# A change to a kernel

A Trainium2 kernel in Tile for eight cores. Each change is traced through the code before it is run; then its result is given, and at the end why.

## The inputs

From the reference program:

~~~python
kernel_name = 'mk_seq_postln_d1_jaxref_r8_4a5c0c'
_drawn_inputs = setup_float32
def setup_float32(seed: int=0):
    np.random.seed(seed)
    _w = jnp.asarray
    def _L0_attn_setup():
        import jax, jax.numpy as jnp
        import numpy as np
        B, T, C, NF = (8, 256, 128, 64)
        EPS = 1e-06
        def mmnorm(x):
            return x / (jnp.max(jnp.abs(x), axis=-1, keepdims=True) + EPS)
        def _scanner(y, x, freq_W, freq_b, out_W, out_b):
            z = jnp.concatenate([y, x], axis=-1)
            f = z @ freq_W + freq_b
            z = jnp.concatenate([jnp.sin(f), jnp.cos(f)], -1) @ out_W + out_b
            return mmnorm(z)
        key = jax.random.key(0)
        ks = jax.random.split(key, 8)
        def w(k, shape, fan_in):
            return jax.random.normal(k, shape, jnp.float32) * (1.0 / np.sqrt(fan_in))
        return {'x': jax.random.normal(ks[0], (B, T, C), jnp.float32), 'attn_W': w(ks[1], (C, 2 * C), C), 'attn_b': jnp.zeros((2 * C,), jnp.float32), 'freq_W': w(ks[2], (2 * C, NF), 2 * C), 'freq_b': jnp.zeros((NF,), jnp.float32), 'out_W': w(ks[3], (2 * NF, C), 2 * NF), 'out_b': jnp.zeros((C,), jnp.float32), 'proj_W': w(ks[4], (C, C), C), 'proj_b': jnp.zeros((C,), jnp.float32), 'identity': jax.random.uniform(ks[5], (C,), jnp.float32)}
    _L0_attn_in = _L0_attn_setup()
    def _L0_ffn_setup():
        import jax, jax.numpy as jnp
        import numpy as np
        TOP_K = 2
        key = jax.random.key(0)
        k1, k2, k3, k4 = jax.random.split(key, 4)
        B, S, H, I, E = (2, 256, 128, 512, 8)
        return {'hidden_states': jax.random.normal(k1, (B, S, H), jnp.float32), 'gate_w': jax.random.normal(k2, (E, H), jnp.float32) * 0.02, 'gate_up_proj': jax.random.normal(k3, (E, 2 * I, H), jnp.float32) * 0.02, 'down_proj': jax.random.normal(k4, (E, H, I), jnp.float32) * 0.02}
    _L0_ffn_in = _L0_ffn_setup()
    _d = {'L0_attn_x': _L0_attn_in['x'], 'L0_attn_attn_W': _L0_attn_in['attn_W'], 'L0_attn_attn_b': _L0_attn_in['attn_b'], 'L0_attn_freq_W': _L0_attn_in['freq_W'], 'L0_attn_freq_b': _L0_attn_in['freq_b'], 'L0_attn_out_W': _L0_attn_in['out_W'], 'L0_attn_out_b': _L0_attn_in['out_b'], 'L0_attn_proj_W': _L0_attn_in['proj_W'], 'L0_attn_proj_b': _L0_attn_in['proj_b'], 'L0_attn_identity': _L0_attn_in['identity'], 'L0_ffn_gate_w': _L0_ffn_in['gate_w'], 'L0_ffn_gate_up_proj': _L0_ffn_in['gate_up_proj'], 'L0_ffn_down_proj': _L0_ffn_in['down_proj']}
    _x0 = _d['L0_attn_x']
    _d['L0_attn_x'] = jax.random.normal(jax.random.fold_in(jax.random.key(0), 1), (8, 512, 128), dtype=_x0.dtype)
    del _x0
    return _d
def setup_float32(seed=0):
    import zlib
    import numpy as np
    out = dict(_drawn_inputs(seed))
    spreads = {'L0_attn_attn_b': (0.0, 0.1),
     'L0_attn_freq_b': (0.0, 0.1),
     'L0_attn_out_b': (0.0, 0.1),
     'L0_attn_proj_b': (0.0, 0.1)}
    factors = {'L0_ffn_gate_w': 7.786, 'L0_ffn_gate_up_proj': 6.804, 'L0_ffn_down_proj': 6.815}
    for name, (base, spread) in spreads.items():
        noise = np.random.default_rng([zlib.crc32(name.encode()), seed]).standard_normal(out[name].shape)
        drawn = base * np.exp(spread * noise) if base else spread * noise
        out[name] = jnp.asarray(drawn.astype(out[name].dtype))
    for name, factor in factors.items():
        out[name] = (out[name] * factor).astype(out[name].dtype)
    return out
def setup_inputs():
    return {k: jnp.asarray(v).astype(jnp.bfloat16) for k, v in setup_float32(0).items()}
~~~

## The kernel

This version passes the check below. Parts that the changes do not touch are left out, as marked.

~~~python
import math
from contextlib import ExitStack
import concourse.bass as bass
import concourse.tile as tile
from concourse import masks, mybir
from concourse.libnrt import (
    PhysicalAddress,
    get_dma_mask_from_physical,
    logical_to_physical_core_id,
)
A = mybir.AluOpType
F = mybir.ActivationFunctionType
DT = mybir.dt
X = mybir.AxisListType.X
INV2PI = 1.0 / (2.0 * math.pi)
TWO_PI = 6.2831845
MAGIC = 12582912.0
SHIFT = 192.0
EPS_MM = 1e-6
EPS_LN = 1e-5
C = 128
T = 512
NCH = 4
E = 8
P = 128
HINTS = {
# ... lines 27 to 118 left out
    "ve_0@act": (9, 0), "ve_1@act": (-44, 0), "ve_2@act": (30, 0), "ve_3@act": (-25, 180), "wT@pool": (28, 0),
    "wd@dve": (-32, 0), "wm_0_0@dve": (-48, -30), "wm_0_1@dve": (41, -60), "wm_1_0@dve": (12, 0),
    "wm_1_1@dve": (-12, 0), "wm_2_0@dve": (20, 0), "wm_2_1@dve": (-37, 0), "wz@dve": (-25, 0),
    "x1T_0@act": (-30, -30), "x1T_1@act": (-31, 0), "x1T_2@act": (35, 0), "x1T_3@act": (48, -90), "x1_0@dve": (31, 0),
    "x1_1@act": (19, 120), "x1_2@dve": (-22, 0), "x1_3@act": (50, 0), "xT_0@dve": (6, 120), "xT_1@dve": (12, -120),
# ... lines 124 to 134 left out
    "z_0_0": (-15, 0), "z_0_1": (51, 0), "z_0_2": (-44, 0), "z_0_3": (-39, 0), "z_8_0": (-30, 0), "z_8_1": (15, -60),
    "z_8_2": (-18, 0), "z_8_3": (-17, 0), "z_x_0": (-37, -60), "z_x_1": (3, -30), "z_x_2": (17, 0), "z_x_3": (-3, 0),
    "zb_0_0": (4, -90), "zb_0_1": (-31, 0), "zb_0_2": (-15, -30), "zb_0_3": (-15, 0), "zb_8_0": (16, -60),
    "zb_8_1": (84, 0), "zb_8_2": (-24, -120), "zb_8_3": (1, 0), "zb_x_0": (1, 0), "zb_x_2": (-1, 0),
    "zl0@dve": (30, 0), "zl_0@dve": (36, 0), "zl_1@dve": (18, 0),
}
def kind(eng, r, w, alloc, mode):
    if eng.startswith("dma") or not w:
        return None
    ty, *ix = w[0]
    if ty in ("f", "kk", "sc", "zu", "m", "me", "r", "u", "dg") and len(ix) == 2:
        k, c = ix
        if ty == "f":
            ty = "fb" if alloc else "K" if r[0][0] == "kk" else "fs" if r[0][-1] == c else "fp"
        if ty == "zu":
            ty = "zb" if alloc else "z"
        return f"{ty}_{k if mode or k in (0, 8) else 'x'}_{c}"
    return "_".join(map(str, w[0])) + ("a" if alloc else "") + "@" + eng
class Order:
    LAT = {
# ... lines 155 to 157 left out
        "pool": {"pe": 75, "dve": 72, "act": 72, "pool": 75},
    }
    def __init__(self, bufs):
        self.ops, self.bufs = [], bufs
        self.writer, self.readers = {}, {}
    def add(self, eng, occ, prio, fn, r=(), w=(), alloc=None, lag=0, post=0):
        dp, dl = HINTS.get(kind(eng, r, w, alloc, 0), (0, 0))
        prio, lag = prio + dp, max(0, lag + dl)
        o = dict(eng=eng, occ=occ, prio=prio, fn=fn, deps=set(), alloc=[alloc] if alloc else [], i=len(self.ops),
                 toks=set(r) | set(w), lag=lag, post=post, start=None)
        for t in r:
            if t in self.writer:
                o["deps"].add(self.writer[t])
        for t in w:
            if t in self.writer:
                o["deps"].add(self.writer[t])
            o["deps"].update(self.readers.get(t, ()))
        for t in r:
            self.readers.setdefault(t, []).append(o["i"])
        for t in w:
            self.writer[t] = o["i"]
            self.readers[t] = []
        o["deps"].discard(o["i"])
        self.ops.append(o)
    def end(self, d, eng):
        d = self.ops[d]
        return d["start"] + d["occ"] + self.LAT.get(d["eng"], {}).get(eng, 0) + d["post"]
    def run(self):
        users = {}
        for o in self.ops:
            for t in o["toks"]:
                users.setdefault(t, []).append(o["i"])
        held = {p: [] for p in self.bufs}
        free = {}
# ... lines 192 to 224 left out
    def issue(self):
        for o in self.order:
            o["fn"]()
def input_shard_spec():
    ax = ("core_a", "core_b", "hbm")
    return {
        "L0_attn_x": (ax, None, None),
        "L0_ffn_gate_up_proj": (ax, None, None),
        "L0_ffn_down_proj": (ax, None, None),
    }
def kernel(tc, ins, outs):
    nc = tc.nc
    f32, f16, bf16 = DT.float32, DT.float16, DT.bfloat16
    out = outs[0]
    x_d = ins["L0_attn_x"]
    PE = nc.tensor
# ... lines 241 to 248 left out
    ):
        S = Order({"A": 3, "B": 3, "C": 2, "s": 6, "hh": 6})
        t = {}
        def load(eng, key, dst, src, arrival):
            eng.dma_start(out=dst, in_=src)
            S.add("dma_" + key, arrival, 0, lambda: None, w=[("in", key)])
        x_tok = cst.tile([P, NCH, C], bf16, name="x_tok")
        xv = x_d[0].rearrange("(c p) d -> p c d", p=P)
        aW = cst.tile([P, 2 * C], bf16, name="aW")
        oW = cst.tile([P, C], bf16, name="oW")
        fW = cst.tile([P, 2, 64], bf16, name="fW")
        ab = cst.tile([P, 2], bf16, name="ab")
        zcol = cst.tile([P, 2], bf16, name="zcol")
        fbrow = cst.tile([1, 64], bf16, name="fbrow")
        gup_n = cst.tile([P, 2, 4 * C], bf16, name="gup_n")
        dn_n = cst.tile([P, 4 * P], bf16, name="dn_n")
        pW = cst.tile([P, C], bf16, name="pW")
        pbc = cst.tile([P, 1], bf16, name="pbc")
        gw = cst.tile([E, C], bf16, name="gw")
        load(nc.sync, "x0", x_tok[:, 0:2], xv[:, 0:2], 2500)
        load(nc.scalar, "aW", aW[:], ins["L0_attn_attn_W"][:, :], 2900)
        load(nc.sync, "fW", fW[:], ins["L0_attn_freq_W"][:, :].rearrange("(a p) f -> p a f", p=P), 3100)
        load(nc.scalar, "oW", oW[:], ins["L0_attn_out_W"][:, :], 3400)
        load(nc.sync, "x1", x_tok[:, 2:4], xv[:, 2:4], 3800)
        load(nc.sync, "fb", fbrow[:], ins["L0_attn_freq_b"][:].unsqueeze(0), 4300)
        load(
            nc.sync, "gup", gup_n[:],
            ins["L0_ffn_gate_up_proj"][0].rearrange("(s p j) h -> p s (j h)", s=2, p=P), 6500,
        )
        load(nc.sync, "dn", dn_n[:], ins["L0_ffn_down_proj"][0], 7500)
        load(nc.sync, "pW", pW[:], ins["L0_attn_proj_W"][:, :], 8200)
        load(nc.sync, "pb", pbc[:], ins["L0_attn_proj_b"][:].unsqueeze(1), 8800)
        load(nc.sync, "gw", gw[:], ins["L0_ffn_gate_w"][:, :], 9400)
        def psum(key, pool, shape, dtype=f32):
            p, tag = {"A": (pA, "zu"), "B": (pB, "f"), "C": (pC, "c")}[pool]
            t[key] = p.tile(shape, dtype, name="_".join(map(str, key)), tag=tag)
            return t[key]
        def sb(key, shape, dtype=f32, tag=None, pool=None):
            t[key] = (pool or fp).tile(shape, dtype, name="_".join(map(str, key)), tag=tag or str(key[0]))
            return t[key]
        MM = lambda n: n * 0.515
        id16 = cst.tile([P, P], f16, name="id16")
        idb = cst.tile([P, P], bf16, name="idb")
        nid16 = cst.tile([P, P], f16, name="nid16")
        nidb = cst.tile([P, P], bf16, name="nidb")
        jc = cst.tile([P, P], f16, name="jc")
        nhalf = cst.tile([P, 1], f32, name="nhalf")
        warm = cst.tile([P, 1], f32, name="warm")
        one0 = cst.tile([P, P], f16, name="one0")
        fones = cst.tile([P, 2 * P], f16, name="fones")
        zl = cst.tile([P, P], f16, name="zl")
        brow = cst.tile([P, 256], f16, name="brow")
        fbl = cst.tile([P, 2, 64], f16, name="fbl")
        recv = [cst.tile([P, E - 1, 2, C], bf16, name=f"recv{h}") for h in range(2)]
        wT = cst.tile([P, E, 12, P], bf16, name="wT")
        wd = cst.tile([P, 2, 2, 64], f16, name="wd")
        abf = cst.tile([P, 2], f32, name="abf")
        xT = cst.tile([P, T], bf16, name="xT")
        qT = cst.tile([P, T], f16, name="qT")
        fbf = cst.tile([1, 2, 64], f32, name="fbf")
        oWT = cst.tile([P, P], f16, name="oWT")
        rzu = cst.tile([P, 256], f16, name="rzu")
        vT = cst.tile([P, T], f32, name="vT")
        xpb = cst.tile([P, NCH, C + 1], f16, name="xpb")
        gwT = cst.tile([P, E], bf16, name="gwT")
        wmine = cst.tile([P, 12, P], bf16, name="wmine")
        V = nc.vector
        def dve(occ, fn, r=(), w=(), prio=-100, **k):
            S.add("dve", occ, prio, fn, r=r, w=w, **k)
        with tc.manual_schedule(engines={mybir.EngineType.Pool}):
            masks.make_identity(nc, id16[:])
            load(nc.gpsimd, "id", zcol[:, 1:2], ins["L0_attn_identity"][:].unsqueeze(1), 3000)
            load(nc.gpsimd, "ob", zcol[:, 0:1], ins["L0_attn_out_b"][:].unsqueeze(1), 3500)
            load(nc.gpsimd, "ab", ab[:], ins["L0_attn_attn_b"][:].rearrange("(a p) -> p a", p=P), 3900)
            for h in range(2):
                nc.gpsimd.memset(recv[h][:], 0.0)
        S.add("pool", 600, -100, lambda: None, w=[("id",)], post=100)
        S.add("pool", 4700, -100, lambda: None, r=[("id",)], w=[("recv",)])
        dve(10, lambda: V.memset(nhalf[:], -0.5), w=[("nhalf",)])
        S.add("act", 1400, -100, lambda: nc.scalar.activation(warm[:], nhalf[:], F.Silu), r=[("nhalf",)])
        dve(74, lambda: V.memset(one0[:], 0.0), w=[("o0",)])
        dve(141, lambda: V.memset(fbl[:], 0.0), w=[("fbl0",)])
        dve(141, lambda: V.memset(fbl[96:97], SHIFT), r=[("fbl0",)], w=[("fbl96",)])
        dve(74, lambda: V.memset(zl[:], 0.0), w=[("zl0",)])
        dve(141, lambda: V.memset(brow[:], 0.0), w=[("brow0",)])
        dve(141, lambda: V.memset(fones[:], 0.0), w=[("fo0",)])
        for i, (row, sl) in enumerate(((0, slice(0, 256)), (32, slice(0, 256)), (64, slice(0, P)), (96, slice(0, 256)))):
            dve(200, lambda row=row, sl=sl: V.memset(fones[row : row + 1, sl], 1.0), r=[("fo0",)], w=[("fones", i)])
        fones_r = [("fones", i) for i in range(4)]
        dve(141, lambda: V.memset(one0[0:1, :], 1.0), r=[("o0",)], w=[("one0",)])
        dve(102, lambda: V.tensor_copy(out=idb[:], in_=id16[:]), r=[("id",)], w=[("idb",)])
        dve(102, lambda: V.tensor_scalar(out=nid16[:], in0=id16[:], scalar1=-1.0, scalar2=None, op0=A.mult), r=[("id",)], w=[("nid",)])
        dve(102, lambda: V.tensor_copy(out=nidb[:], in_=nid16[:]), r=[("nid",)], w=[("nidb",)], prio=-40)
        dve(102, lambda: V.tensor_scalar(out=jc[:], in0=id16[:], scalar1=-1.0 / C, scalar2=None, op0=A.add), r=[("id",)], w=[("jc",)], prio=-30)
        dve(10, lambda: V.memset(xpb[:, :, C : C + 1], math.sqrt(EPS_LN * C)), w=[("xr1",)], prio=-30)
        dve(240, lambda: V.tensor_scalar(
            out=wd[:], in0=fW[:].unsqueeze(2).broadcast_to([P, 2, 2, 64]), scalar1=INV2PI, scalar2=None, op0=A.mult),
            r=[("in", "fW")], w=[("wd",)])
        wabf = wd[:, :, 0, :]
        dve(70, lambda: V.tensor_copy(out=zl[:, 64:65], in_=zcol[:, 1:2]), r=[("in", "id"), ("zl0",)], w=[("zl", 1)])
        dve(70, lambda: V.tensor_copy(out=zl[:, 0:1], in_=zcol[:, 0:1]), r=[("in", "ob"), ("zl0",)], w=[("zl", 0)])
        dve(70, lambda: V.tensor_copy(out=abf[:], in_=ab[:]), r=[("in", "ab")], w=[("abf",)])
        for h in range(2):
            dve(102, lambda h=h: V.tensor_scalar(
                out=fbf[:, h, :], in0=fbrow[:], scalar1=INV2PI, scalar2=0.25 * h, op0=A.mult, op1=A.add),
                r=[("in", "fb")], w=[("fbf", h)])
        dve(135, lambda: V.tensor_copy(out=fbl[0:1], in_=fbf[:]), r=[("fbf", 0), ("fbf", 1), ("fbl0",)], w=[("fblh",)])
        dve(202, lambda: V.tensor_sub(out=fbl[32:33], in0=fbf[:], in1=fbl[0:1]), r=[("fblh",)], w=[("fbll",)])
        def b_pe():
            b = psum(("b",), "A", [P, 256])
            PE.matmul(b[:, 0:C], zl[:], wabf, start=True, stop=True, skip_group_check=True)
            PE.matmul(b[:, C : 2 * C], zl[:], id16[:], start=False, stop=True, skip_group_check=True)
        S.add("pe", 220, -100, b_pe, r=[("zl", 0), ("zl", 1), ("wd",), ("id",)], w=[("b",)], alloc=("A", ("b",)))
        dve(198, lambda: V.tensor_copy(
            out=fbl[64:65], in_=t["b",][64:65, 0:64].unsqueeze(1).broadcast_to([1, 2, 64])), r=[("b",), ("fbl0",)], w=[("fbli",)])
        S.add("act", 158, -100, lambda: nc.scalar.copy(out=brow[0:1, 0:C], in_=t["b",][0:1, C : 2 * C]), r=[("b",), ("brow0",), ("fbli",)], w=[("brow", 0)])
        S.add("act", 158, -100, lambda: nc.scalar.copy(out=brow[0:1, C : 2 * C], in_=t["b",][0:1, 0:C]), r=[("b",), ("brow0",), ("fbli",)], w=[("brow", 1)])
        brow_r = [("brow", 0), ("brow", 1), ("one0",)]
        fblf = fbl[:].rearrange("p a f -> p (a f)")
        fbl_r = [("fblh",), ("fbll",), ("fbli",), ("fbl96",)] + fones_r
        def xT_pe(h):
            ps = psum(("xp_", h), "C", [P, 256], bf16)
            for c in range(2):
                PE.transpose(ps[:, c * P : (c + 1) * P], x_tok[:, h * 2 + c, :], idb[:])
        def q_pe(h):
            PE.matmul(psum(("q", h), "B", [P, 256])[:], aW[:, 0:C], xT[:, h * 256 : h * 256 + 256], start=True, stop=True)
        for h in range(2):
            hs = slice(h * 256, h * 256 + 256)
            S.add("pe", 214, -100 + h, lambda h=h: xT_pe(h), r=[("in", f"x{h}"), ("idb",)], w=[("xp_", h)], alloc=("C", ("xp_", h)))
            S.add("dve", 331, -100 + h, lambda h=h, hs=hs: V.tensor_copy(out=xT[:, hs], in_=t["xp_", h][:]), r=[("xp_", h)], w=[("xT", h)])
            S.add("pe", 213, -100 + h, lambda h=h: q_pe(h), r=[("xT", h), ("in", "aW")], w=[("q", h)], alloc=("B", ("q", h)))
            S.add("act", 358, -100 + h, lambda h=h, hs=hs: nc.scalar.activation(qT[:, hs], t["q", h][:], F.Identity, bias=abf[:, 0:1]),
                  r=[("q", h), ("abf",)], w=[("qT", h)])
        wz = cst.tile([P, P], f16, name="wz")
        dve(74, lambda: V.memset(wz[:], 0.0), w=[("wz",)], prio=-300)
        def filler(i, n, pool="C"):
            ps = psum(("fill", i), pool, [P, P])
            for _ in range(n):
                PE.matmul(ps[:], wz[:], wz[:], start=True, stop=True, skip_group_check=True)
        for i in range(17):
            S.add("pe", 214, 900 + i, lambda i=i: filler(i, 2), r=[("wz",)], w=[("fill", i)], alloc=("C", ("fill", i)))
        S.add("pe", 107, -80, lambda: PE.transpose(psum(("oWp",), "C", [P, P], bf16)[:], oW[:], idb[:]), r=[("in", "oW"), ("idb",)], w=[("oWp",)], alloc=("C", ("oWp",)))
        S.add("act", 158, -80, lambda: nc.scalar.copy(out=oWT[:], in_=t["oWp",][:]), r=[("oWp",)], w=[("oWT",)])
        dve(102, lambda: V.tensor_copy(out=rzu[:, 0:C], in_=oW[:]), r=[("in", "oW")], w=[("rzu", 0)], prio=-80)
        S.add("pe", 107, -80, lambda: PE.matmul(psum(("mp",), "C", [P, P])[:], oWT[:], wabf, start=True, stop=True), r=[("oWT",), ("wd",)], w=[("mp",)], alloc=("C", ("mp",)))
        S.add("act", 158, -80, lambda: nc.scalar.copy(out=rzu[:, C:256], in_=t["mp",][:]), r=[("mp",)], w=[("rzu", 1)])
        rzu_r = [("rzu", 0), ("rzu", 1)]
        def phys(arm, r):
            return logical_to_physical_core_id(arm.logical - arm.logical % 8 + r, arm.node_id_4, trn_type="TRN2")
# ... lines 398 to 404 left out
        def w_pe(g):
            ps = psum(("tw", g), "C", [P, 4, P], bf16 if g < 2 else f32)
            for j in range(4):
                if g < 2:
                    PE.transpose(ps[:, j, :], gup_n[:, g, j * C : (j + 1) * C], idb[:])
                else:
                    PE.matmul(
                        ps[:, j, :], dn_n[:].rearrange("p (i j) -> p j i", j=4)[:, j, :], jc[:],
                        start=(j == 0), stop=True, skip_group_check=True,
                    )
        def w_act(g, h):
            V.tensor_copy(
                out=wmine[:, g * 4 + 2 * h : g * 4 + 2 * h + 2].rearrange("p j i -> p (j i)"),
                in_=t["tw", g][:, 2 * h : 2 * h + 2].rearrange("p j i -> p (j i)"),
            )
# ... lines 420 to 439 left out
        def v_pe(h):
            v_ps = psum(("v_ps", h), "C", [P, 256])
            PE.matmul(v_ps[:], aW[:, C : 2 * C], xT[:, h * 256 : h * 256 + 256], start=True, stop=True)
        def x_pe(h):
            xp = psum(("xp", h), "C", [P, 2, C])
            for c in range(2):
                PE.matmul(xp[:, c], xT[:, (2 * h + c) * P : (2 * h + c + 1) * P], jc[:], start=(c == 0), stop=False, skip_group_check=True)
                PE.matmul(xp[:, c], pbm[:], jc[:], start=False, stop=True, skip_group_check=True)
        pbm = cst.tile([P, P], f16, name="pbm")
        pbf = cst.tile([P, 1], f32, name="pbf")
        pWT = cst.tile([P, C], f16, name="pWT")
        pWc = cst.tile([P, C], f16, name="pWc")
        def pbm_dve():
            nc.vector.tensor_copy(out=pbf[:], in_=pbc[:])
            nc.vector.tensor_scalar(out=pbm[:], in0=id16[:], scalar1=0.0, scalar2=pbf[:], op0=A.mult, op1=A.add)
        def p1_pe():
            PE.transpose(psum(("p1",), "C", [P, C], bf16)[:], pW[:], idb[:])
        def p2_pe():
            PE.matmul(psum(("p2",), "C", [P, C])[:], pWT[:], jc[:], start=True, stop=True)
        def g_pe():
            PE.transpose(psum(("gwp",), "C", [P, E], bf16)[:], gw[:], idb[0:E, 0:E])
# ... lines 461 to 476 left out
        wa2 = wd[:, 0].rearrange("p h f -> p (h f)")
        wb2 = wd[:, 1].rearrange("p h f -> p (h f)")
# ... lines 479 to 481 left out
        rot = lambda k, i: t["dg", k, i]
        def f_bias(k, c, n):
            f = psum(("f", k, c), "B", [P, P])
            w = min(n, P)
            rhs = fones[:, P - w : 2 * P - w] if c * P < n else fones[:, P : 2 * P]
            PE.matmul(f[:], fblf, rhs, start=True, stop=False, skip_group_check=True)
        def f_mm(k, c, lo, hi, lhsT, rhs):
            PE.matmul(t["f", k, c][:, lo:hi], lhsT(), rhs(), start=False, stop=False, skip_group_check=True)
        def f_sub(k, c):
            neg = nid16 if k == 0 else nidb
            PE.matmul(t["f", k, c][:], neg[:], t["kk", k, c][:], start=False, stop=True, skip_group_check=True)
        def round_f(k, c):
            if k == 0:
                kk = sb(("kk", k, c), [P, P], f16, f"kf{c}", stp)
                nc.vector.tensor_scalar(
                    out=kk[:], in0=t["f", k, c][:], scalar1=MAGIC, scalar2=MAGIC, op0=A.add, op1=A.subtract
                )
            else:
                nc.scalar.copy(out=sb(("kk", k, c), [P, P], bf16, f"kk{c}", stp)[:], in_=t["f", k, c][:])
        def a_sin(k, c):
            sc = sb(("sc", k, c), [P, P], f16, f"sc{c}", stp)
            nc.scalar.activation(sc[:], t["f", k, c][:], F.Sin, scale=TWO_PI)
        def z_bias(k, c, w):
            zu = psum(("zu", k, c), "A", [P, 256])
            PE.matmul(zu[:, 0:w], one0[:], brow[:, 0:w], start=True, stop=False, skip_group_check=True)
        def z_mm(k, c, w):
            PE.matmul(t["zu", k, c][:, 0:w], t["sc", k, c][:], rzu[:, 0:w], start=False, stop=True, skip_group_check=True)
        def d_max(k, c):
            m = sb(("m", k, c), [P, 1], f32, f"m{c}", stp)
            nc.vector.tensor_reduce(
                out=m[:], in_=t["zu", k, c][:, 0:C], axis=X, op=A.max, apply_absolute_value=True
            )
        def d_me(k, c):
            me = sb(("me", k, c), [P, 1], f32, f"me{c}", stp)
            nc.vector.tensor_scalar(out=me[:], in0=t["m", k, c][:], scalar1=EPS_MM, scalar2=None, op0=A.add)
        def d_r(k, c):
            nc.vector.reciprocal(sb(("r", k, c), [P, 1], f32, f"r{c}", stp)[:], t["me", k, c][:])
        def a_u(k, c):
            u = sb(("u", k, c), [P, 2, 2, 64], f16, f"u{c}", stp)
            uin = t["zu", k, c][:, C:256].rearrange("p (a f) -> p a f", a=2).unsqueeze(2).broadcast_to([P, 2, 2, 64])
            nc.scalar.copy(out=u[:], in_=uin)
        def d_dg(k, c):
            dg = sb(("dg", k, c), [P, P], f16, f"dg{c}", stp)
            nc.vector.tensor_scalar(out=dg[:], in0=id16[:], scalar1=t["r", k, c][:], scalar2=None, op0=A.mult)
        O = dict(fb=14, fm=-5, kk=-24, K=-6, sin=8, zb=-25, z=0, max=20, me=29, r=1, u=-13, dg=-24)
        G = dict(fb=0, zb=100, max=60, u=150, dg=30)
        for k, n in enumerate(steps):
            last = k == len(steps) - 1
            for c in range(NCH):
                pr = 3 * k + c
                f = ("f", k, c)
                S.add("pe", 66, pr + O["fb"], lambda k=k, c=c, n=n: f_bias(k, c, n), r=fbl_r, w=[f], alloc=("B", f), lag=G["fb"])
                mms = []
                cs = lambda i: slice(i * P, (i + 1) * P)
                if k == 0:
                    lo = 1 if c == 0 else 0
                    mms.append((0, P, lambda: wb2, lambda c=c: qT[:, cs(c)], [("qT", c // 2), ("wd",)]))
                    mms.append((lo, P, lambda: wa2, lambda c=c, lo=lo: qT[:, c * P + lo - 1 : c * P + P - 1], [("qT", c // 2), ("qT", max(c - 1, 0) // 2), ("wd",)]))
                else:
                    j = k - 1
                    src = lambda i: [("u", j, i), ("dg", j, i)]
                    if n < P:
                        if c > 0:
                            mms.append((0, n, lambda j=j, c=c: ua(j, c - 1), lambda j=j, c=c, n=n: rot(j, c - 1)[:, P - n : P], src(c - 1)))
                        mms.append((n, P, lambda j=j, c=c: ua(j, c), lambda j=j, c=c, n=n: rot(j, c)[:, 0 : P - n], src(c)))
                    elif c >= n // P:
                        i = c - n // P
                        mms.append((0, P, lambda j=j, i=i: ua(j, i), lambda j=j, i=i: rot(j, i)[:], src(i)))
                    mms.append((0, P, lambda j=j, c=c: ub(j, c), lambda j=j, c=c: rot(j, c)[:], src(c)))
                for lo, hi, l, r_, rd in mms:
                    S.add("pe", MM(hi - lo), pr + O["fm"], lambda k=k, c=c, a=(lo, hi, l, r_): f_mm(k, c, *a), r=rd, w=[f])
                if k == 0:
                    S.add("dve", 198, pr + O["kk"], lambda k=k, c=c: round_f(k, c), r=[f], w=[("kk", k, c)])
                else:
                    S.add("act", 158, pr + O["kk"], lambda k=k, c=c: round_f(k, c), r=[f], w=[("kk", k, c)])
                S.add("pe", 66, pr + O["K"], lambda k=k, c=c: f_sub(k, c), r=[("kk", k, c), ("nid",), ("nidb",)], w=[f])
                S.add("act", 158, pr + O["sin"], lambda k=k, c=c: a_sin(k, c), r=[f], w=[("sc", k, c)])
                w = C if last else 256
                zu = ("zu", k, c)
                S.add("pe", MM(w), pr + O["zb"], lambda k=k, c=c, w=w: z_bias(k, c, w), r=brow_r + ([("kk", k, c)] if last else []), w=[zu], alloc=("A", zu), lag=0 if last else G["zb"])
                S.add("pe", MM(w), pr + O["z"], lambda k=k, c=c, w=w: z_mm(k, c, w), r=[("sc", k, c)] + rzu_r, w=[zu])
                S.add("dve", 198, pr + O["max"], lambda k=k, c=c: d_max(k, c), r=[zu], w=[("m", k, c)], lag=G["max"])
                S.add("dve", 69, pr + O["me"], lambda k=k, c=c: d_me(k, c), r=[("m", k, c)], w=[("me", k, c)])
                if not last:
                    S.add("dve", 75, pr + O["r"], lambda k=k, c=c: d_r(k, c), r=[("me", k, c)], w=[("r", k, c)])
                    S.add("act", 264, pr + O["u"], lambda k=k, c=c: a_u(k, c), r=[zu, ("m", k, c)], w=[("u", k, c)], lag=G["u"])
                    S.add("dve", 163, pr + O["dg"], lambda k=k, c=c: d_dg(k, c), r=[("r", k, c)], w=[("dg", k, c)], lag=G["dg"])
        L = len(steps) - 1
        x1T = cst.tile([P, T], f16, name="x1T")
        def a_sq(key, src):
            v = sb(("ve",) + key, [P, 1], f32, "ve")
            j = sb(("jk",) + key, [P, C + 1], bf16, "jk")
            nc.scalar.activation(j[:], src, F.Square, scale=1.0 / math.sqrt(C), accum_out=v[:])
        def g_pow(key):
            nc.gpsimd.tensor_tensor(sb(("rs",) + key, [P, 1], f32, "rs")[:], t[("ve",) + key][:], nhalf[:], A.pow)
        def d_scale(key, dst, src):
            nc.vector.tensor_scalar(out=dst, in0=src, scalar1=t[("rs",) + key][:], scalar2=None, op0=A.mult)
        def zT_bias(c):
            PE.matmul(psum(("zT", c), "C", [P, P])[:], brow[:, 0:C], one0[:], start=True, stop=False)
        def zT_mm(c):
            PE.matmul(t["zT", c][:], rzu[:, 0:C], t["sc", L, c][:], start=False, stop=True)
        def d_y(c):
            nc.vector.tensor_tensor(
                out=sb(("yT", c), [P, P], f16)[:], in0=t["zT", c][:], in1=vT[:, c * P : (c + 1) * P], op=A.mult
            )
        def h_mm(c):
            h = psum(("h", c), "B", [P, C + 1])
            PE.matmul(h[:], t["dgm", c][:], xpb[:, c], start=True, stop=False, skip_group_check=True)
            PE.matmul(h[:, 0:C], t["yT", c][:], pWc[:], start=False, stop=True, skip_group_check=True)
        def d_dgm(c):
            nc.vector.tensor_scalar(
                out=sb(("dgm", c), [P, P], f16)[:], in0=id16[:], scalar1=t["me", L, c][:], scalar2=None, op0=A.mult)
        def x_T(c):
            PE.transpose(psum(("xt", c), "A", [P, P], f16)[:], t["x1", c][:], id16[:])
# ... lines 596 to 616 left out
        def l_mm(h, b):
            tv = x1T[:, h * 256 : h * 256 + 256].rearrange("k (p b) -> k b p", b=2)[:, b, :]
            lx = psum(("lx", h, b), "C", [P, E + C])
            PE.matmul(lx[:, 0:E], tv, gwT[:], start=True, stop=True, skip_group_check=True)
            PE.matmul(lx[:, E : E + C], tv, jc[:], start=False, stop=True, skip_group_check=True)
        def d_m8(h, b):
            m8 = sb(("m8", h, b), [P, 8])
            nc.vector.max(out=m8[:], in_=lxs[h, b][:, 0:E])
        def d_ns(h, b):
            m8 = t["m8", h, b]
            nc.vector.tensor_scalar(
                out=sb(("ns", h, b), [P, 1])[:], in0=m8[:, 0:1], scalar1=m8[:, 1:2], scalar2=-0.5, op0=A.add, op1=A.mult
            )
        def a_th(h, b):
            nc.scalar.activation(sb(("th", h, b), [P, E])[:], lxs[h, b][:, 0:E], F.Tanh, bias=t["ns", h, b][:])
        def a_lx(h, b):
            w = lxs[h, b] = cst.tile([P, E + C + 1], f32, name=f"lxs{h}{b}")
            nc.scalar.copy(out=w[:, 0 : E + C], in_=t["lx", h, b][:])
            accs[h, b] = w[:, E : E + C]
            nc.gpsimd.memset(w[:, E + C : E + C + 1], math.sqrt(EPS_LN * C))
        def d_sg(h, b):
            nc.vector.tensor_scalar(out=sb(("sg", h, b), [P, E])[:], in0=t["th", h, b][:], scalar1=0.5, scalar2=0.5, op0=A.mult, op1=A.add)
        def d_ce(h, b):
            ces[h, b] = cst.tile([P, E], f32, name=f"ce{h}{b}")
            nc.vector.scalar_tensor_tensor(
                out=ces[h, b][:], in0=lxs[h, b][:, 0:E], scalar=t["m8", h, b][:, 1:2], in1=t["sg", h, b][:], op0=A.is_ge, op1=A.mult
            )
# ... lines 644 to 654 left out
        HT = T // 2
        def up_mm(h, e, jj, s):
            tk = slice(h * HT, (h + 1) * HT)
            ps = psum(("gu"[s], h, e, jj), "AB"[s], [P, 2, HT])
            for j2 in range(2):
                PE.matmul(ps[:, j2, :], wT[:, e, s * 4 + jj * 2 + j2, :], x1T[:, tk], start=(j2 == 0), stop=True, skip_group_check=True)
        def a_silu(h, e, jj):
            nc.scalar.activation(sb(("s", h, e, jj), [P, 2, HT], bf16)[:], t["g", h, e, jj][:], F.Silu)
        def d_hh(h, e, jj):
            nc.vector.tensor_tensor(
                out=sb(("hh", h, e, jj), [P, 2, HT], bf16)[:], in0=t["u", h, e, jj][:], in1=t["s", h, e, jj][:], op=A.mult
            )
        def down(h, e, jj):
            if jj == 0:
                psum(("y", h, e), "C", [P, 2, C])
            y, hh = t["y", h, e], t["hh", h, e, jj]
            for j2 in range(2):
                for b in range(2):
                    PE.matmul(
                        y[:, b], hh[:, j2].rearrange("k (p b) -> k b p", b=2)[:, b, :],
                        wT[:, e, 8 + jj * 2 + j2, :],
                        start=(jj == 0 and j2 == 0 and b == 0), stop=(jj == 1 and j2 == 1), skip_group_check=True,
                    )
        def d_acc(h, e, b):
            acc, ce = accs[h, b], ces[h, b]
            nc.vector.scalar_tensor_tensor(
                out=acc[:], in0=t["y", h, e][:, b], scalar=ce[:, e : e + 1], in1=acc, op0=A.mult, op1=A.add
            )
        def a_t(h, e, b):
            nc.scalar.activation(sb(("t", h, e, b), [P, C])[:], t["y", h, e][:, b], F.Copy, scale=ces[h, b][:, e : e + 1])
        def g_acc(h, e, b):
            nc.gpsimd.tensor_tensor(accs[h, b], accs[h, b], t["t", h, e, b][:], A.add)
        o_sb = [cst.tile([P, 2, C], bf16, name=f"o_sb{h}") for h in range(2)]
        def send(h):
            for arm in tc.SwitchCoreId([mybir.EngineType.Pool], n=256):
# ... lines 690 to 692 left out
                if rank == 0:
# ... lines 694 to 696 left out
                    cc.wait_inc(hsem[h], total, acquire=[recv[h][:]])
                else:
                    cc.remote_dma(
                        recv[h][:, rank - 1], o_sb[h][:], remote_sem=hsem[h], pid=pa.pnc, routing_id=pa.rid,
                        dma_engine_mask=get_dma_mask_from_physical(int(arm) % 128, root),
                    )
            ov = out[:, h * HT : (h + 1) * HT, :].rearrange("r (p b) d -> p r b d", b=2)
            nc.sync.dma_start(out=ov[:, 0], in_=o_sb[h][:])
            nc.sync.dma_start(out=ov[:, 1:8], in_=recv[h][:])
        ve2 = [cst.tile([P, 2], f32, name=f"ve2{h}") for h in range(2)]
        rs2 = [cst.tile([P, 2], f32, name=f"rs2{h}") for h in range(2)]
        nhalf2 = cst.tile([P, 2], f32, name="nhalf2")
        dve(10, lambda: V.memset(nhalf2[:], -0.5), w=[("nhalf2",)], prio=-30)
        def a_sq2(h, b):
            j = sb(("jk", "b", h, b), [P, C + 1], bf16, "jk")
            nc.scalar.activation(j[:], lxs[h, b][:, E:], F.Square, scale=1.0 / math.sqrt(C), accum_out=ve2[h][:, b : b + 1])
        def g_pow2(h):
            nc.gpsimd.tensor_tensor(rs2[h][:], ve2[h][:], nhalf2[:], A.pow)
        for h in range(2):
            for e in range(E):
                for jj in range(2):
                    pr = 200 + (h * E + e) * 10 + jj * 4
                    xr_ = [("x1T", 2 * h), ("x1T", 2 * h + 1), ("wT",)]
                    for s in range(2):
                        S.add("pe", 264, pr, lambda a=(h, e, jj, s): up_mm(*a), r=xr_, w=[("gu"[s], h, e, jj)], alloc=("AB"[s], ("gu"[s], h, e, jj)))
                    S.add("act", 478, pr, lambda a=(h, e, jj): a_silu(*a), r=[("g", h, e, jj)], w=[("s", h, e, jj)], alloc=("s", ("s", h, e, jj)))
                    S.add("dve", 602, pr, lambda a=(h, e, jj): d_hh(*a), r=[("u", h, e, jj), ("s", h, e, jj)], w=[("hh", h, e, jj)], alloc=("hh", ("hh", h, e, jj)))
                    y = ("y", h, e)
                    S.add("pe", 264, pr, lambda a=(h, e, jj): down(*a), r=[("hh", h, e, jj)], w=[y], alloc=("C", y) if jj == 0 else None)
                for b in range(2):
                    acc, ce = ("acc", h, b), ("ce", h, b)
                    if (b == 0 and e % 2 == 0) or e == E - 1:
                        S.add("dve", 263, pr, lambda a=(h, e, b): d_acc(*a), r=[y, ce], w=[acc])
                    else:
                        S.add("act", 251, pr, lambda a=(h, e, b): a_t(*a), r=[y, ce], w=[("t", h, e, b)])
                        S.add("pool", 409, pr, lambda a=(h, e, b): g_acc(*a), r=[("t", h, e, b)], w=[acc])
# ... lines 733 to 735 left out
            S.add("pool", 505, pr, lambda h=h: g_pow2(h), r=[("ve2", h, 0), ("ve2", h, 1), ("nhalf2",)], w=[("rs2", h)])
            S.add("dve", 196, pr, lambda h=h: nc.vector.tensor_scalar(out=o_sb[h][:, 0], in0=accs[h, 0], scalar1=rs2[h][:, 0:1], scalar2=None, op0=A.mult), r=[("rs2", h), ("acc", h, 0)], w=[("o", h, 0)])
            S.add("act", 251, pr, lambda h=h: nc.scalar.activation(o_sb[h][:, 1], accs[h, 1], F.Copy, scale=rs2[h][:, 1:2]), r=[("rs2", h), ("acc", h, 1)], w=[("o", h, 1)])
            S.add("pool", 400, pr, lambda h=h: send(h), r=[("o", h, 0), ("o", h, 1)])
# ... lines 740 to 743 left out
~~~

## The check

Each version is built for the chip and then run in the instruction-level simulator with its race detector on. The run must end, and the outputs must be finite and agree with the reference within bounds. A version can fail by a data race, a semaphore race, a deadlock, NaN or inf, wrong values, a read of memory that it has not written, or a refusal by the build. The simulator fills memory that was never written with NaN and refuses most reads of bytes that still belong to an earlier tile. Tile gives a tile its slot at its first write; tiles of one tag take their slots in the order in which the code first writes them, while other ready work may be reordered; a deadlock over slots is found when the kernel is built.

## Change 1, to the kernel above

~~~diff
--- before.py
+++ after.py
@@ -138,6 +138,8 @@
     "zb_8_1": (84, 0), "zb_8_2": (-24, -120), "zb_8_3": (1, 0), "zb_x_0": (1, 0), "zb_x_2": (-1, 0),
     "zl0@dve": (30, 0), "zl_0@dve": (36, 0), "zl_1@dve": (18, 0),
 }
+STEP_HINTS = {
+}
 def kind(eng, r, w, alloc, mode):
     if eng.startswith("dma") or not w:
         return None
@@ -161,8 +163,9 @@
         self.ops, self.bufs = [], bufs
         self.writer, self.readers = {}, {}
     def add(self, eng, occ, prio, fn, r=(), w=(), alloc=None, lag=0, post=0):
-        dp, dl = HINTS.get(kind(eng, r, w, alloc, 0), (0, 0))
-        prio, lag = prio + dp, max(0, lag + dl)
+        for hints in (HINTS, STEP_HINTS):
+            dp, dl = hints.get(kind(eng, r, w, alloc, hints is STEP_HINTS), (0, 0))
+            prio, lag = prio + dp, max(0, lag + dl)
         o = dict(eng=eng, occ=occ, prio=prio, fn=fn, deps=set(), alloc=[alloc] if alloc else [], i=len(self.ops),
                  toks=set(r) | set(w), lag=lag, post=post, start=None)
         for t in r:
@@ -266,19 +269,19 @@
         pbc = cst.tile([P, 1], bf16, name="pbc")
         gw = cst.tile([E, C], bf16, name="gw")
         load(nc.sync, "x0", x_tok[:, 0:2], xv[:, 0:2], 2500)
-        load(nc.scalar, "aW", aW[:], ins["L0_attn_attn_W"][:, :], 2900)
+        load(nc.scalar, "aW", aW[:], ins["L0_attn_attn_W"][:, :], 2800)
         load(nc.sync, "fW", fW[:], ins["L0_attn_freq_W"][:, :].rearrange("(a p) f -> p a f", p=P), 3100)
-        load(nc.scalar, "oW", oW[:], ins["L0_attn_out_W"][:, :], 3400)
-        load(nc.sync, "x1", x_tok[:, 2:4], xv[:, 2:4], 3800)
-        load(nc.sync, "fb", fbrow[:], ins["L0_attn_freq_b"][:].unsqueeze(0), 4300)
+        load(nc.sync, "fb", fbrow[:], ins["L0_attn_freq_b"][:].unsqueeze(0), 3500)
+        load(nc.sync, "oW", oW[:], ins["L0_attn_out_W"][:, :], 3900)
+        load(nc.sync, "x1", x_tok[:, 2:4], xv[:, 2:4], 4400)
         load(
             nc.sync, "gup", gup_n[:],
-            ins["L0_ffn_gate_up_proj"][0].rearrange("(s p j) h -> p s (j h)", s=2, p=P), 6500,
+            ins["L0_ffn_gate_up_proj"][0].rearrange("(s p j) h -> p s (j h)", s=2, p=P), 6300,
         )
-        load(nc.sync, "dn", dn_n[:], ins["L0_ffn_down_proj"][0], 7500)
-        load(nc.sync, "pW", pW[:], ins["L0_attn_proj_W"][:, :], 8200)
-        load(nc.sync, "pb", pbc[:], ins["L0_attn_proj_b"][:].unsqueeze(1), 8800)
-        load(nc.sync, "gw", gw[:], ins["L0_ffn_gate_w"][:, :], 9400)
+        load(nc.sync, "dn", dn_n[:], ins["L0_ffn_down_proj"][0], 7100)
+        load(nc.sync, "pW", pW[:], ins["L0_attn_proj_W"][:, :], 7500)
+        load(nc.sync, "pb", pbc[:], ins["L0_attn_proj_b"][:].unsqueeze(1), 7900)
+        load(nc.sync, "gw", gw[:], ins["L0_ffn_gate_w"][:, :], 8300)
         def psum(key, pool, shape, dtype=f32):
             p, tag = {"A": (pA, "zu"), "B": (pB, "f"), "C": (pC, "c")}[pool]
             t[key] = p.tile(shape, dtype, name="_".join(map(str, key)), tag=tag)
@@ -296,7 +299,7 @@
         warm = cst.tile([P, 1], f32, name="warm")
         one0 = cst.tile([P, P], f16, name="one0")
         fones = cst.tile([P, 2 * P], f16, name="fones")
-        zl = cst.tile([P, P], f16, name="zl")
+        zl = [cst.tile([P, P], f16, name=f"zl{i}") for i in range(2)]
         brow = cst.tile([P, 256], f16, name="brow")
         fbl = cst.tile([P, 2, 64], f16, name="fbl")
         recv = [cst.tile([P, E - 1, 2, C], bf16, name=f"recv{h}") for h in range(2)]
@@ -304,8 +307,9 @@
         wd = cst.tile([P, 2, 2, 64], f16, name="wd")
         abf = cst.tile([P, 2], f32, name="abf")
         xT = cst.tile([P, T], bf16, name="xT")
-        qT = cst.tile([P, T], f16, name="qT")
-        fbf = cst.tile([1, 2, 64], f32, name="fbf")
+        aqT = cst.tile([P, P], bf16, name="aqT")
+        mW = [cst.tile([P, P], f16, name=f"mW{a}") for a in range(2)]
+        bqb = cst.tile([P, P], f16, name="bqb")
         oWT = cst.tile([P, P], f16, name="oWT")
         rzu = cst.tile([P, 256], f16, name="rzu")
         vT = cst.tile([P, T], f32, name="vT")
@@ -318,8 +322,8 @@
         with tc.manual_schedule(engines={mybir.EngineType.Pool}):
             masks.make_identity(nc, id16[:])
             load(nc.gpsimd, "id", zcol[:, 1:2], ins["L0_attn_identity"][:].unsqueeze(1), 3000)
-            load(nc.gpsimd, "ob", zcol[:, 0:1], ins["L0_attn_out_b"][:].unsqueeze(1), 3500)
-            load(nc.gpsimd, "ab", ab[:], ins["L0_attn_attn_b"][:].rearrange("(a p) -> p a", p=P), 3900)
+            load(nc.gpsimd, "ab", ab[:], ins["L0_attn_attn_b"][:].rearrange("(a p) -> p a", p=P), 3600)
+            load(nc.gpsimd, "ob", zcol[:, 0:1], ins["L0_attn_out_b"][:].unsqueeze(1), 4200)
             for h in range(2):
                 nc.gpsimd.memset(recv[h][:], 0.0)
         S.add("pool", 600, -100, lambda: None, w=[("id",)], post=100)
@@ -328,8 +332,10 @@
         S.add("act", 1400, -100, lambda: nc.scalar.activation(warm[:], nhalf[:], F.Silu), r=[("nhalf",)])
         dve(74, lambda: V.memset(one0[:], 0.0), w=[("o0",)])
         dve(141, lambda: V.memset(fbl[:], 0.0), w=[("fbl0",)])
-        dve(141, lambda: V.memset(fbl[96:97], SHIFT), r=[("fbl0",)], w=[("fbl96",)])
-        dve(74, lambda: V.memset(zl[:], 0.0), w=[("zl0",)])
+        for h in range(2):
+            dve(110, lambda h=h: V.memset(fbl[96:97, h], SHIFT + 0.25 * h), r=[("fbl0",)], w=[("fbl96", h)])
+        for i in range(2):
+            dve(74, lambda i=i: V.memset(zl[i][:], 0.0), w=[("zl0", i)])
         dve(141, lambda: V.memset(brow[:], 0.0), w=[("brow0",)])
         dve(141, lambda: V.memset(fones[:], 0.0), w=[("fo0",)])
         for i, (row, sl) in enumerate(((0, slice(0, 256)), (32, slice(0, 256)), (64, slice(0, P)), (96, slice(0, 256)))):
@@ -345,40 +351,46 @@
             out=wd[:], in0=fW[:].unsqueeze(2).broadcast_to([P, 2, 2, 64]), scalar1=INV2PI, scalar2=None, op0=A.mult),
             r=[("in", "fW")], w=[("wd",)])
         wabf = wd[:, :, 0, :]
-        dve(70, lambda: V.tensor_copy(out=zl[:, 64:65], in_=zcol[:, 1:2]), r=[("in", "id"), ("zl0",)], w=[("zl", 1)])
-        dve(70, lambda: V.tensor_copy(out=zl[:, 0:1], in_=zcol[:, 0:1]), r=[("in", "ob"), ("zl0",)], w=[("zl", 0)])
+        dve(70, lambda: V.tensor_copy(out=zl[0][:, 64:65], in_=zcol[:, 1:2]), r=[("in", "id"), ("zl0", 0)], w=[("zl", 0)])
+        dve(70, lambda: V.tensor_copy(out=zl[1][:, 0:1], in_=zcol[:, 0:1]), r=[("in", "ob"), ("zl0", 1)], w=[("zl", 1)])
         dve(70, lambda: V.tensor_copy(out=abf[:], in_=ab[:]), r=[("in", "ab")], w=[("abf",)])
-        for h in range(2):
-            dve(102, lambda h=h: V.tensor_scalar(
-                out=fbf[:, h, :], in0=fbrow[:], scalar1=INV2PI, scalar2=0.25 * h, op0=A.mult, op1=A.add),
-                r=[("in", "fb")], w=[("fbf", h)])
-        dve(135, lambda: V.tensor_copy(out=fbl[0:1], in_=fbf[:]), r=[("fbf", 0), ("fbf", 1), ("fbl0",)], w=[("fblh",)])
-        dve(202, lambda: V.tensor_sub(out=fbl[32:33], in0=fbf[:], in1=fbl[0:1]), r=[("fblh",)], w=[("fbll",)])
+        dve(163, lambda: V.tensor_scalar(out=bqb[:], in0=wz[:], scalar1=abf[:, 0:1], scalar2=None, op0=A.add), r=[("abf",), ("wz",)], w=[("bqb",)])
+        fbd = fbrow[:].unsqueeze(1).broadcast_to([1, 2, 64])
+        dve(135, lambda: V.tensor_scalar(out=fbl[0:1], in0=fbd, scalar1=INV2PI, scalar2=None, op0=A.mult), r=[("in", "fb"), ("fbl0",)], w=[("fblh",)])
+        dve(202, lambda: V.scalar_tensor_tensor(out=fbl[32:33], in0=fbd, scalar=INV2PI, in1=fbl[0:1], op0=A.mult, op1=A.subtract), r=[("fblh",)], w=[("fbll",)])
+        def bi_pe():
+            PE.matmul(psum(("bi",), "A", [P, C])[:], zl[0][:], wabf, start=True, stop=True)
         def b_pe():
             b = psum(("b",), "A", [P, 256])
-            PE.matmul(b[:, 0:C], zl[:], wabf, start=True, stop=True, skip_group_check=True)
-            PE.matmul(b[:, C : 2 * C], zl[:], id16[:], start=False, stop=True, skip_group_check=True)
-        S.add("pe", 220, -100, b_pe, r=[("zl", 0), ("zl", 1), ("wd",), ("id",)], w=[("b",)], alloc=("A", ("b",)))
+            PE.matmul(b[:, 0:C], zl[1][:], wabf, start=True, stop=True, skip_group_check=True)
+            PE.matmul(b[:, C : 2 * C], zl[1][:], id16[:], start=False, stop=True, skip_group_check=True)
+        S.add("pe", 107, -100, bi_pe, r=[("zl", 0), ("wd",)], w=[("bi",)], alloc=("A", ("bi",)))
         dve(198, lambda: V.tensor_copy(
-            out=fbl[64:65], in_=t["b",][64:65, 0:64].unsqueeze(1).broadcast_to([1, 2, 64])), r=[("b",), ("fbl0",)], w=[("fbli",)])
-        S.add("act", 158, -100, lambda: nc.scalar.copy(out=brow[0:1, 0:C], in_=t["b",][0:1, C : 2 * C]), r=[("b",), ("brow0",), ("fbli",)], w=[("brow", 0)])
-        S.add("act", 158, -100, lambda: nc.scalar.copy(out=brow[0:1, C : 2 * C], in_=t["b",][0:1, 0:C]), r=[("b",), ("brow0",), ("fbli",)], w=[("brow", 1)])
+            out=fbl[64:65], in_=t["bi",][64:65, 0:64].unsqueeze(1).broadcast_to([1, 2, 64])), r=[("bi",), ("fbl0",)], w=[("fbli",)])
+        S.add("pe", 220, -90, b_pe, r=[("zl", 1), ("wd",), ("id",)], w=[("b",)], alloc=("A", ("b",)))
+        S.add("act", 158, -90, lambda: nc.scalar.copy(out=brow[0:1, 0:C], in_=t["b",][0:1, C : 2 * C]), r=[("b",), ("brow0",)], w=[("brow", 0)])
+        S.add("act", 158, -90, lambda: nc.scalar.copy(out=brow[0:1, C : 2 * C], in_=t["b",][0:1, 0:C]), r=[("b",), ("brow0",)], w=[("brow", 1)])
         brow_r = [("brow", 0), ("brow", 1), ("one0",)]
         fblf = fbl[:].rearrange("p a f -> p (a f)")
-        fbl_r = [("fblh",), ("fbll",), ("fbli",), ("fbl96",)] + fones_r
+        fbl_r = [("fblh",), ("fbll",), ("fbli",), ("fbl96", 0), ("fbl96", 1)] + fones_r
         def xT_pe(h):
             ps = psum(("xp_", h), "C", [P, 256], bf16)
             for c in range(2):
                 PE.transpose(ps[:, c * P : (c + 1) * P], x_tok[:, h * 2 + c, :], idb[:])
-        def q_pe(h):
-            PE.matmul(psum(("q", h), "B", [P, 256])[:], aW[:, 0:C], xT[:, h * 256 : h * 256 + 256], start=True, stop=True)
+        def aq_pe():
+            PE.transpose(psum(("aqp",), "B", [P, P], bf16)[:], aW[:, 0:C], idb[:])
+        def m_pe(a):
+            PE.matmul(psum(("mWp", a), "B", [P, P])[:], aqT[:], wd[:, a].rearrange("p h f -> p (h f)"), start=True, stop=True)
+        S.add("pe", 107, -100, aq_pe, r=[("in", "aW"), ("idb",)], w=[("aqp",)], alloc=("B", ("aqp",)))
+        S.add("dve", 198, -100, lambda: V.tensor_copy(out=aqT[:], in_=t["aqp",][:]), r=[("aqp",)], w=[("aqT",)])
+        for a in (1, 0):
+            S.add("pe", 107, -100, lambda a=a: m_pe(a), r=[("aqT",), ("wd",)], w=[("mWp", a)], alloc=("B", ("mWp", a)))
+        S.add("dve", 198, -100, lambda: V.tensor_copy(out=mW[1][:], in_=t["mWp", 1][:]), r=[("mWp", 1)], w=[("mW", 1)])
+        S.add("act", 158, -100, lambda: nc.scalar.copy(out=mW[0][:], in_=t["mWp", 0][:]), r=[("mWp", 0)], w=[("mW", 0)])
         for h in range(2):
             hs = slice(h * 256, h * 256 + 256)
             S.add("pe", 214, -100 + h, lambda h=h: xT_pe(h), r=[("in", f"x{h}"), ("idb",)], w=[("xp_", h)], alloc=("C", ("xp_", h)))
             S.add("dve", 331, -100 + h, lambda h=h, hs=hs: V.tensor_copy(out=xT[:, hs], in_=t["xp_", h][:]), r=[("xp_", h)], w=[("xT", h)])
-            S.add("pe", 213, -100 + h, lambda h=h: q_pe(h), r=[("xT", h), ("in", "aW")], w=[("q", h)], alloc=("B", ("q", h)))
-            S.add("act", 358, -100 + h, lambda h=h, hs=hs: nc.scalar.activation(qT[:, hs], t["q", h][:], F.Identity, bias=abf[:, 0:1]),
-                  r=[("q", h), ("abf",)], w=[("qT", h)])
         wz = cst.tile([P, P], f16, name="wz")
         dve(74, lambda: V.memset(wz[:], 0.0), w=[("wz",)], prio=-300)
         def filler(i, n, pool="C"):
@@ -535,8 +547,11 @@
                 cs = lambda i: slice(i * P, (i + 1) * P)
                 if k == 0:
                     lo = 1 if c == 0 else 0
-                    mms.append((0, P, lambda: wb2, lambda c=c: qT[:, cs(c)], [("qT", c // 2), ("wd",)]))
-                    mms.append((lo, P, lambda: wa2, lambda c=c, lo=lo: qT[:, c * P + lo - 1 : c * P + P - 1], [("qT", c // 2), ("qT", max(c - 1, 0) // 2), ("wd",)]))
+                    xs = [("xT", c // 2), ("xT", max(c - 1, 0) // 2)]
+                    mms.append((0, P, lambda: mW[1][:], lambda c=c: xT[:, cs(c)], [("xT", c // 2), ("mW", 1)]))
+                    mms.append((lo, P, lambda: mW[0][:], lambda c=c, lo=lo: xT[:, c * P + lo - 1 : c * P + P - 1], xs + [("mW", 0)]))
+                    mms.append((0, P, lambda: wb2, lambda: bqb[:], [("bqb",), ("wd",)]))
+                    mms.append((lo, P, lambda: wa2, lambda lo=lo: bqb[:, lo:], [("bqb",), ("wd",)]))
                 else:
                     j = k - 1
                     src = lambda i: [("u", j, i), ("dg", j, i)]
@@ -549,7 +564,7 @@
                         mms.append((0, P, lambda j=j, i=i: ua(j, i), lambda j=j, i=i: rot(j, i)[:], src(i)))
                     mms.append((0, P, lambda j=j, c=c: ub(j, c), lambda j=j, c=c: rot(j, c)[:], src(c)))
                 for lo, hi, l, r_, rd in mms:
-                    S.add("pe", MM(hi - lo), pr + O["fm"], lambda k=k, c=c, a=(lo, hi, l, r_): f_mm(k, c, *a), r=rd, w=[f])
+                    S.add("pe", MM(hi - lo) if k else 60, pr + O["fm"], lambda k=k, c=c, a=(lo, hi, l, r_): f_mm(k, c, *a), r=rd, w=[f])
                 if k == 0:
                     S.add("dve", 198, pr + O["kk"], lambda k=k, c=c: round_f(k, c), r=[f], w=[("kk", k, c)])
                 else:
~~~

### Trace

**Step 1. The diff, hunk by hunk.**
- `STEP_HINTS` is an empty dict. `add` now loops over `HINTS` and `STEP_HINTS`.
- Loads: `oW` moves from the scalar queue to sync, `fb` moves up, and arrival estimates change.
- `zl` becomes a list of two [128,128] f16 tiles.
- `qT` and `fbf` go. `aqT` (bf16), `mW[0..1]` (f16) and `bqb` (f16) come, all in `cst`.
- The Pool-queue loads of `ab` and `ob` swap places.
- `fbl[96:97]` is written per half, with 192 and 192.25. The `zl` memsets become two, with tokens `("zl0", i)`.
- The bias block: `bqb` is built from `wz` and `abf`; `fbl` rows 0 and 32 come straight from `fbrow`; `bi_pe` and `b_pe` each take an "A" PSUM tile.
- `q_pe` and the `qT` activation are replaced by `aq_pe`, `m_pe` and copies into `mW`, on "B" PSUM tiles.
- The k = 0 list has four matmuls per chunk: two on `xT`, two on `bqb`.
- The occupancy estimate of the k = 0 matmuls becomes 60.

**Step 2. The hints loop.** With `STEP_HINTS` empty, the second pass gets `(0, 0)`, so `prio` is unchanged and `lag = max(0, lag)` is idempotent. `kind` must accept the new tokens: for `("f", 0, c)` without `alloc` it evaluates `r[0][0] == "kk"` and `r[0][-1] == c`. For the bias matmul `r[0]` is `("bqb",)`, whose last item is a string, so the comparison is simply false. No exception arises.

**Step 3. The loads.** Each `load` still registers `w=[("in", key)]` under the same key, and the readers name those keys. `aW` is read by `aq_pe` with `("in", "aW")`, and `fbrow` by the `fblh` op with `("in", "fb")`. Both are registered earlier in the program. Closed.

**Step 4. The two `zl` tiles.** Column 64 of `zl[0]` holds the identity vector; column 0 of `zl[1]` holds `out_b`. `bi_pe` computes `zl[0].T @ wabf`, whose row 64 is the identity vector times the halves, and `fbli` reads `t["bi",][64:65, 0:64]`. `b_pe` puts `out_b @ wabf` in row 0, columns 0..127, and `out_b` in row 0, columns 128..255. The `brow` copies take `[0:1, C:2C]` and `[0:1, 0:C]`, matching the former meaning. The second matmul has `start=False` on columns whose bits the first one's start cleared, so it overwrites, as the Trainium skill's PSUM page describes.

The dropped `("fbli",)` dependency of the `brow` copies put them after `fbli` in `Order`'s computed order, when both read the `b` tile. Now `fbli` reads the `bi` tile and the copies read the `b` tile. Two live tiles do not share a bank, so the two reads no longer meet in one.

**Step 5. `fbl` constants.** Is 192.25 exact in f16? Between 128 and 256 the spacing is 0.125, so yes. The quarter turn formerly came from `scalar2=0.25 * h` in `fbf`; now it comes with row 96. Row 0 holds the rounded value of `fbrow * INV2PI`, and row 32 its residual: `(fbd * INV2PI) - fbl[0:1]`. Both inputs start at partition 0, the same quadrant. The row-32 op reads token `("fblh",)`, registered just above, and `fblh` depends on `("fbl0",)`. Values agree with the old sum.

**Step 6. The folded weights.** `aqT` is the transpose of `aW[:, 0:C]`, and `m_pe(a)` forms `aqT.T @ wd[:, a]`, that is, Wq times the frequency weights. With `lhsT = mW[a]` and `rhs = xT`, the product equals `wd.T @ (Wq.T @ xT)`, which is the former `wa2`/`wb2` on `qT` without bias. The bias part is `wd.T @ bqb`, with `bqb` holding the per-partition q bias in every column. For c = 0, `lo` = 1: output columns 1..127, moving `xT[:, 0:127]` and `bqb[:, 1:]`, 127 columns each. For c = 3, `lo` = 0: `xT[:, 383:511]` and all of `bqb`. Shapes fit. "B" takes `aqp`, `mWp 1`, `mWp 0` against a count of three in `Order`.

**Step 7. Who writes `wz` before `bqb` reads it?** The new line is
`dve(163, lambda: V.tensor_scalar(out=bqb[:], in0=wz[:], scalar1=abf[:, 0:1], ...), r=[("abf",), ("wz",)], w=[("bqb",)])`.
The Python name is no problem in itself: the lambda runs in `issue`, after `wz = cst.tile(...)` has been executed.

The token is another matter. `add` makes a read dependency only under `if t in self.writer`. When `bqb` is added, has anything registered `("wz",)` as written? From `S = Order(...)` to this line all registrations are printed, and none writes `("wz",)`. The one writer is `dve(74, lambda: V.memset(wz[:], 0.0), w=[("wz",)], prio=-300)`, which stands further down, after the `xT` loop. So `bqb` (say index i) gets a dependency on `abf` and none on the memset.

**Step 8. Does priority −300 still put the memset first?** At `bqb`, `self.readers.setdefault(("wz",), []).append(i)` is run. When the memset is added later, `for t in w` does `o["deps"].update(self.readers.get(t, ()))`, so its dependencies contain i. The memset is therefore made to follow `bqb`, as a write after a read. The body of `run` is left out; if it respects `deps`, as its purpose demands, no priority can lift the memset over `bqb`. The `wz@dve` hint of −25 changes only priority.

`issue` then calls `o["fn"]()` in `self.order`, so the `bqb` instruction is traced first. Its `wz` has had no write at that point, so Tile has no producer to wait for, and it orders the later memset after the read.

**Step 9. What that read meets.** `wz` is a `cst` tile written nowhere earlier; the printed fillers read it only, with the token registered after the memset. Never-written memory is NaN in the simulator. The k = 0 bias matmuls read `bqb` for every `f` chunk. The read itself precedes any NaN downstream, and a tile gets its slot only at its first write, so `wz` has no bytes of its own when read.

**Step 10. Remaining places.** Mixed bf16 `xT` with f16 `mW`: both are 2-byte floating operands, as with `xT` and `jc` in `x_pe`. Any unseen reader of `qT` or `fbf` cannot be ruled out, but none is printed. The space change is small.

**Step 11. Weighing.** The algebra closes, but the registration order of `("wz",)` inverts the memset and its new reader on every schedule that honours `deps`. The forecast is a failure through a read of `wz` before anything has written it. A refusal by the builder over a tile without a slot is the less likely form.

Verdict before the run: it reads memory that it has not written, or goes out of bounds (chance of passing: 4 in 100).

### Result

The version read memory that it had not written, or went out of bounds.

~~~text
concourse.bass_interp.WorkerFailure: Worker process crashed during simulation: 1 (exit code 1), 2 (exit code 1), 3 (exit code 1), 4 (exit code 1), 5 (exit code 1), 6 (exit code 1), 7 (exit code 1), 8 (exit code 1)
Worker 1 raised RuntimeError: Attempt to read data for sbuf tensor wz_176 (id: 47) accessed memory that's uninitialized
(The other workers' errors are in this exception's `raised`, and on stderr.)
~~~

## Trying a fix

Steps 7 to 9 found this fault. The message names `wz_176`, the `cst` tile `wz`, as uninitialized when read. Its reader is the `bqb` op, registered before the `V.memset(wz[:], 0.0)` op. A repair must register `("wz",)` as written first, so tile and memset move above `bqb`.

~~~diff
--- before.py
+++ after.py
@@ -355,4 +355,6 @@
         dve(70, lambda: V.tensor_copy(out=zl[1][:, 0:1], in_=zcol[:, 0:1]), r=[("in", "ob"), ("zl0", 1)], w=[("zl", 1)])
         dve(70, lambda: V.tensor_copy(out=abf[:], in_=ab[:]), r=[("in", "ab")], w=[("abf",)])
+        wz = cst.tile([P, P], f16, name="wz")
+        dve(74, lambda: V.memset(wz[:], 0.0), w=[("wz",)], prio=-300)
         dve(163, lambda: V.tensor_scalar(out=bqb[:], in0=wz[:], scalar1=abf[:, 0:1], scalar2=None, op0=A.add), r=[("abf",), ("wz",)], w=[("bqb",)])
         fbd = fbrow[:].unsqueeze(1).broadcast_to([1, 2, 64])
@@ -392,6 +394,4 @@
             S.add("pe", 214, -100 + h, lambda h=h: xT_pe(h), r=[("in", f"x{h}"), ("idb",)], w=[("xp_", h)], alloc=("C", ("xp_", h)))
             S.add("dve", 331, -100 + h, lambda h=h, hs=hs: V.tensor_copy(out=xT[:, hs], in_=t["xp_", h][:]), r=[("xp_", h)], w=[("xT", h)])
-        wz = cst.tile([P, P], f16, name="wz")
-        dve(74, lambda: V.memset(wz[:], 0.0), w=[("wz",)], prio=-300)
         def filler(i, n, pool="C"):
             ps = psum(("fill", i), pool, [P, P])
~~~

The memset becomes the registered writer of `("wz",)`, so `bqb` depends on it and is issued after it; the fillers keep the same dependency. No tile or byte is added. The remaining risk is a second fault that the first one hid: a left-out reader of `qT`, a changed order of PSUM allocations, or the precision of the folded f16 weights. The algebra of the change closes, so a pass is likely. Chance of passing: 85 in 100.

The patched version was refused by the build.

~~~text
AssertionError
~~~

### A second try, on top of the first

The first fault is gone from the message, but the first patch fell short: the build now stops on a bare `AssertionError`, with no tile or line named. The earlier version reached simulation, and the patch altered only registration. With `("wz",)` written first, the memset no longer waits for `bqb` and so for `ab` at 3600; all 17 printed fillers read `("wz",)`, so they may start long before that. Each takes a "C" tile, of which `Order` counts two, so the computed order of PE work and PSUM tiles shifts. Likely an assertion in a left-out part of `run`, or one over slots, rejects that order. A repair has to give `bqb` a written source while keeping the accepted order. `id16` times 0.0 plus the bias, as in `pbm_dve`, does so, with the `("wz",)` token and the memset back in place.

~~~diff
--- before.py
+++ after.py
@@ -355,7 +355,5 @@
         dve(70, lambda: V.tensor_copy(out=zl[1][:, 0:1], in_=zcol[:, 0:1]), r=[("in", "ob"), ("zl0", 1)], w=[("zl", 1)])
         dve(70, lambda: V.tensor_copy(out=abf[:], in_=ab[:]), r=[("in", "ab")], w=[("abf",)])
-        wz = cst.tile([P, P], f16, name="wz")
-        dve(74, lambda: V.memset(wz[:], 0.0), w=[("wz",)], prio=-300)
-        dve(163, lambda: V.tensor_scalar(out=bqb[:], in0=wz[:], scalar1=abf[:, 0:1], scalar2=None, op0=A.add), r=[("abf",), ("wz",)], w=[("bqb",)])
+        dve(163, lambda: V.tensor_scalar(out=bqb[:], in0=id16[:], scalar1=0.0, scalar2=abf[:, 0:1], op0=A.mult, op1=A.add), r=[("abf",), ("id",), ("wz",)], w=[("bqb",)])
         fbd = fbrow[:].unsqueeze(1).broadcast_to([1, 2, 64])
         dve(135, lambda: V.tensor_scalar(out=fbl[0:1], in0=fbd, scalar1=INV2PI, scalar2=None, op0=A.mult), r=[("in", "fb"), ("fbl0",)], w=[("fblh",)])
@@ -394,4 +392,6 @@
             S.add("pe", 214, -100 + h, lambda h=h: xT_pe(h), r=[("in", f"x{h}"), ("idb",)], w=[("xp_", h)], alloc=("C", ("xp_", h)))
             S.add("dve", 331, -100 + h, lambda h=h, hs=hs: V.tensor_copy(out=xT[:, hs], in_=t["xp_", h][:]), r=[("xp_", h)], w=[("xT", h)])
+        wz = cst.tile([P, P], f16, name="wz")
+        dve(74, lambda: V.memset(wz[:], 0.0), w=[("wz",)], prio=-300)
         def filler(i, n, pool="C"):
             ps = psum(("fill", i), pool, [P, P])
~~~

`bqb` now reads only `id16` and `abf`, both written, and the fillers still follow the memset. The `("id",)` edge is met well before `abf`, so the order should equal the one that reached simulation. No tile is added. The risks are that the assertion has another source that this order does not avoid, or that simulation beyond the old crash shows a race or a wrong value. The inference from a bare message keeps the odds moderate. Chance of passing: 72 in 100.

The patched version passed the check.

The pass confirms that `bqb` needed a written source; the patched version was not run on a chip. The fault is cured with more order than the data need: `bqb` keeps a `("wz",)` read that it no longer makes, so the memset and the fillers still stand behind it and `ab`, and early filling is given up. Whether the build accepts `bqb` without that token was not tried. "A repair must register `("wz",)` as written first" is false: this patch does not. The "C" slot account of the `AssertionError` guesses at left-out lines. So does the second try's claim that a repair has to keep the accepted order: one other order was refused, and no run shows that all others would be.

## Why change 1 failed

The rule comes from the code of `Order.add`: a read gains a dependency only `if t in self.writer`, while a later write takes on every reader already recorded. Priority -300 cannot undo that. In the kernel before the change the memset stood at the same late place, but its printed readers, the fillers, were registered after it.

The source may be mended in two ways: register the writer first, or read something already written. The first alone was refused by the build. The second passed with `id16` times 0.0 and with the earlier registration order kept. The two tries differ both in source and in order, so the runs fit an assertion that depends on the computed order, but do not show which one it is.

The failing version could give wrong values on a chip too: by the code, `bqb` would add leftover SBUF bytes to the q bias, and `bqb` enters the first step's `f`. Not run.

The trace in hindsight. Steps 7 and 8 decided it. Step 8 leaned on the left-out body of `run`; the first message bears it out.

Step 9 is false where it says "`wz` has no bytes of its own when read": the message names a read of SBUF tensor `wz_176`, so the tile had a place whose bytes were uninitialized. The result settles step 11's doubt whether the builder would refuse first: it did not.

The trace did not ask what the late memset does to the fillers, which wait behind `bqb` and so behind `ab`. The refusal of the first try shows that registering the memset earlier is not a free move. The patched version bears out steps 5 and 6 and the mixed bf16 and f16 operands of step 10 within the check's bounds.

To carry over. When a change adds a reader of an existing tile to an op list whose `add` links a read only to writers already registered, check that the writer's registration stands above the new reader's; a more urgent priority on the writer does not mend it, since the writer then depends on the reader. Moving a registration can also change the computed order, so check what else then starts earlier.
